# Feed-forward down projection computed in token-major form without the transpose back, with the last half-chunk's FFN operands moved into idle key slots and the tail reordered

A Trainium2 kernel in raw Bass, reviewed for correctness before it was run.

## The reference

~~~python
import numpy as np
import jax
import jax.numpy as jnp
def _softmax(x, axis=-1):
    return jax.nn.softmax(x, axis=axis)
def _gelu(x):
    return jax.nn.gelu(x, approximate=True)
def _silu(x):
    return jax.nn.silu(x)
def _sigmoid(x):
    return jax.nn.sigmoid(x)
def _layernorm(x, axis=-1, eps=1e-05):
    m = jnp.mean(x, axis=axis, keepdims=True)
    v = jnp.var(x, axis=axis, keepdims=True)
    return (x - m) / jnp.sqrt(v + eps)
def _scatter_add(tgt, idx, src, axis=0):
    return tgt.at[idx].add(src)
def _segment_sum(src, seg, n):
    return jax.ops.segment_sum(src, seg, n)
kernel_name = 'mk_seq_preln_d1_jaxref_r8_7f64cf'
def setup_inputs(seed: int=0):
    np.random.seed(seed)
    _w = jnp.asarray
    def _L0_attn_setup():
        import jax, jax.numpy as jnp
        import numpy as np
        B, S, D, H = (2, 256, 256, 16)
        HD = D // H
        def _alibi_slopes(num_heads):
            ratio = 2.0 ** (-8.0 / num_heads)
            return ratio ** jnp.arange(1, num_heads + 1, dtype=jnp.float32)
        key = jax.random.key(seed)
        ks = jax.random.split(key, 9)
        sd = 1.0 / np.sqrt(D)
        inp = {'x': jax.random.normal(ks[0], (B, S, D), dtype=jnp.float32)}
        for i, name in enumerate(['Wq', 'Wk', 'Wv', 'Wo']):
            inp[name] = jax.random.normal(ks[1 + i], (D, D), dtype=jnp.float32) * sd
        for i, name in enumerate(['bq', 'bk', 'bv', 'bo']):
            inp[name] = jax.random.normal(ks[5 + i], (D,), dtype=jnp.float32) * 0.02
        return inp
    _L0_attn_in = _L0_attn_setup()
    def _L0_ffn_setup():
        import jax, jax.numpy as jnp
        import numpy as np
        EPS = 1e-08
        def _quantize(w):
            gamma = jnp.mean(jnp.abs(w))
            return jnp.clip(jnp.round(w / (gamma + EPS)), -1.0, 1.0)
        def _bitlinear(x, w):
            return jnp.matmul(x, _quantize(w).T)
        key = jax.random.key(seed)
        k1, k2, k3, k4 = jax.random.split(key, 4)
        d, h = (256, 704)
        x = jax.random.normal(k1, (4, 256, d), dtype=jnp.float32)
        w1 = jax.random.normal(k2, (h, d), dtype=jnp.float32)
        w2 = jax.random.normal(k3, (h, d), dtype=jnp.float32)
        w3 = jax.random.normal(k4, (d, h), dtype=jnp.float32)
        return {'x': x, 'w1': w1, 'w2': w2, 'w3': w3}
    _L0_ffn_in = _L0_ffn_setup()
    _d = {'L0_attn_x': _L0_attn_in['x'], 'L0_attn_Wq': _L0_attn_in['Wq'], 'L0_attn_bq': _L0_attn_in['bq'], 'L0_attn_Wk': _L0_attn_in['Wk'], 'L0_attn_bk': _L0_attn_in['bk'], 'L0_attn_Wv': _L0_attn_in['Wv'], 'L0_attn_bv': _L0_attn_in['bv'], 'L0_attn_Wo': _L0_attn_in['Wo'], 'L0_attn_bo': _L0_attn_in['bo'], 'L0_ffn_w1': _L0_ffn_in['w1'], 'L0_ffn_w2': _L0_ffn_in['w2'], 'L0_ffn_w3': _L0_ffn_in['w3']}
    _x0 = _d['L0_attn_x']
    _d['L0_attn_x'] = jax.random.normal(jax.random.fold_in(jax.random.key(seed), 1), (1, 2048, 256), dtype=_x0.dtype)
    del _x0
    return _d
def reference(L0_attn_x, L0_attn_Wq, L0_attn_bq, L0_attn_Wk, L0_attn_bk, L0_attn_Wv, L0_attn_bv, L0_attn_Wo, L0_attn_bo, L0_ffn_w1, L0_ffn_w2, L0_ffn_w3):
    def _L0_attn_ref(x, Wq, bq, Wk, bk, Wv, bv, Wo, bo):
        import jax, jax.numpy as jnp
        import numpy as np
        B, S, D, H = (2, 256, 256, 16)
        HD = D // H
        def _alibi_slopes(num_heads):
            ratio = 2.0 ** (-8.0 / num_heads)
            return ratio ** jnp.arange(1, num_heads + 1, dtype=jnp.float32)
        b, s, d = x.shape
        def proj(W, bias):
            return (x @ W + bias).reshape(b, s, H, HD).transpose(0, 2, 1, 3)
        q, k, v = (proj(Wq, bq), proj(Wk, bk), proj(Wv, bv))
        scores = jnp.einsum('bhqd,bhkd->bhqk', q, k) / jnp.sqrt(jnp.float32(HD))
        distances = jnp.arange(1 - s, 1, dtype=jnp.float32)
        bias = _alibi_slopes(H)[None, :, None, None] * distances[None, None, None, :]
        scores = scores + bias
        causal = jnp.tril(jnp.ones((s, s), dtype=bool))[None, None]
        scores = jnp.where(causal, scores, jnp.finfo(scores.dtype).min)
        attn = jax.nn.softmax(scores, axis=-1)
        ctx = jnp.einsum('bhqk,bhkd->bhqd', attn, v)
        ctx = ctx.transpose(0, 2, 1, 3).reshape(b, s, d)
        return ctx @ Wo + bo
    def _L0_ffn_ref(x, w1, w2, w3):
        import jax, jax.numpy as jnp
        import numpy as np
        EPS = 1e-08
        def _quantize(w):
            gamma = jnp.mean(jnp.abs(w))
            return jnp.clip(jnp.round(w / (gamma + EPS)), -1.0, 1.0)
        def _bitlinear(x, w):
            return jnp.matmul(x, _quantize(w).T)
        x1 = _bitlinear(x, w1)
        x2 = _bitlinear(x, w2)
        hidden = jax.nn.sigmoid(x1) * x2
        return _bitlinear(hidden, w3)
    x = L0_attn_x
    x = x + _L0_attn_ref(_layernorm(x, axis=-1), L0_attn_Wq, L0_attn_bq, L0_attn_Wk, L0_attn_bk, L0_attn_Wv, L0_attn_bv, L0_attn_Wo, L0_attn_bo)
    x = x + _L0_ffn_ref(_layernorm(x, axis=-1), L0_ffn_w1, L0_ffn_w2, L0_ffn_w3)
    return x
_drawn_inputs = setup_inputs
def setup_inputs(seed=0):
    import zlib
    import numpy as np
    out = dict(_drawn_inputs(seed))
    spreads = {}
    factors = {'L0_attn_bq': 6.572, 'L0_attn_bk': 8.0}
    for name, (base, spread) in spreads.items():
        noise = np.random.default_rng([zlib.crc32(name.encode()), seed]).standard_normal(out[name].shape)
        drawn = base * np.exp(spread * noise) if base else spread * noise
        out[name] = jnp.asarray(drawn.astype(out[name].dtype))
    for name, factor in factors.items():
        out[name] = (out[name] * factor).astype(out[name].dtype)
    return out
~~~

## The kernel before

This version passed the check below.

Parts that the change does not touch are left out, as marked.

~~~python
import concourse.bass as bass
from concourse import mybir
from contextlib import ExitStack
def preln_layer(nc, x, Wq, bq, Wk, bk, Wv, bv, Wo, bo, w1, w2, w3, alibi, out):
    F32, F32R, BF16 = mybir.dt.float32, mybir.dt.float32r, mybir.dt.bfloat16
    ALU = mybir.AluOpType
    ACT = mybir.ActivationFunctionType
    AX = mybir.AxisListType
    _, T, D = x.shape
    FH = w1.shape[0]
    H = 16
    HD = D // H
    P = 128
    CH = 512
    NCH = T // CH
    TPC = CH // P
    G = 4
    NHG = H // G
    KT = D // P
    FT = (FH + P - 1) // P
    FROWS = [min(P, FH - i * P) for i in range(FT)]
    HALF = CH // 2
    EPS = 1e-5
    QEPS = 1e-8
    NEG = -3.0e38
    VW = HD + 1
    R_ALIBI = 4 * HD
    R_MAX = 96
    R_END = R_MAX + 2
    KSLOTS, QSLOTS, PSLOTS = 8, 3, 7
    SBANKS, MBANKS = 3, 3
    K_DMAS, Q_DMAS, PART_DMAS = 2, 3, 2 * (P // (G * HD))
    units = [(c, hg) for c in range(NCH) for hg in range(NHG)]
    NU = len(units)
    n_steps = [TPC * (c + 1) for c, _ in units]
    first_step = [sum(n_steps[:u]) for u in range(NU + 1)]
    NS = first_step[NU]
# ... lines 38 to 48 left out
    LOADS_AT, TURNS_AT = 7, 9
# ... lines 50 to 65 left out
    for s in range(NS):
        bank_use += [("turn", *use) for use in step_turns[s]]
        bank_use += [("swap", step_swap[s])] if step_swap[s] else []
    use_no = {x: i for i, x in enumerate(bank_use)}
    turns_to = [0]
    for use in bank_use:
        turns_to.append(turns_to[-1] + (use[0] == "turn"))
    def pre_groups(c):
        return ([("xT", c, k) for k in range(KT)] + [(w, c, m) for m in range(KT) for w in "kq"]
                + [("v", c, i) for i in range(TPC // 2)])
    weight_groups = [("w", i, k) for i in range(3) for k in range(2)]
    def post_groups(c):
        up = [[("up", c, h, m) for m in range(FT)] for h in range(2)]
        if c == NCH - 1:
            return ([("wo", c, 0), ("wo", c, 1), ("x2T", c, 0)] + up[0] + [("x2T", c, 1)] + up[1][0:1]
                    + [("down", c, 0)] + up[1][1:2] + [("back", c, 0)] + up[1][2:] + [("down", c, 1), ("back", c, 1)])
        return ([("wo", c, 0), ("wo", c, 1), None, None, ("x2T", c, 0)] + up[0]
                + [("x2T", c, 1), ("down", c, 0), up[1][0], ("back", c, 0)] + up[1][1:]
                + [None, ("down", c, 1), None, ("back", c, 1)])
    POST_AT = [None, 8, 8, 42]
    late = [("up", NCH - 2, 1, FT - 2), ("up", NCH - 2, 1, FT - 1), ("down", NCH - 2, 1), ("back", NCH - 2, 1)]
    side = [None] * NS
    for c in range(NCH):
        lst = pre_groups(c + 1) if c + 1 < NCH else []
        lst = lst + (weight_groups if c == 0 else [None] * (POST_AT[c] - len(lst)) + post_groups(c - 1))
        for i, g in enumerate(lst):
            if g and g not in late:
                side[phase0[c] + i] = g
    head_groups = pre_groups(0) + [("gamma",)]
    post = post_groups(NCH - 1)
    tail_groups = [("ctxT",), late[0], ("ctxB",), late[1], *post[0:2], late[2], post[2], late[3], *post[3:]]
    order = head_groups + [g for g in side if g] + tail_groups
    number = {g: i for i, g in enumerate(order)}
    READS_LAST = {"gamma": "v", "ctxT": "v", "ctxB": "a", "xT": "a", "k": "a", "q": "a", "v": "v", "w": "v", "wo": "v",
                  "x2T": "v", "up": "v", "down": "a", "back": "v"}
    NHEAD, NTAIL0 = len(head_groups), len(order) - len(tail_groups)
    bank_of, prev_user, emptied = [], [], []
    last = {}
    for i, g in enumerate(order):
        b = i % (1 + SBANKS) if i < NHEAD else (i - NTAIL0) % (1 + SBANKS) if i >= NTAIL0 else 0
        bank_of.append(b)
        prev_user.append(last.get(b))
        last[b] = i
        e = READS_LAST[g[0]]
        emptied.append((e, 1 + sum(READS_LAST[q[0]] == e for q in order[:i])))
    LN_AT = {0: 10, 1: 20, 2: -9, 3: -9}
    splits = [g for g in order if g[0] in "kq"]
    split_no = {g: i for i, g in enumerate(splits)}
    halves = [g for g in order if g[0] in ("x2T", "up")]
    half_no = {g: i for i, g in enumerate(halves)}
    TERN_STEPS = range(0, 6)
    ups = [g for g in order if g[0] == "up"]
    up_no = {g: i for i, g in enumerate(ups)}
    parts = nc.dram_tensor("parts", (2, NCH, NHG, 2, HD, G, CH), F32, kind="Internal").ap()
    alibi_parts = nc.dram_tensor("alibi_parts", (2, H, T), F32, kind="Internal").ap()
    rden_dram = nc.dram_tensor("rden_dram", (NCH, H, CH), F32, kind="Internal").ap()
    ctx_dram = nc.dram_tensor("ctx_dram", (NCH, NHG, G, 32, CH), F32, kind="Internal").ap()
    es = ExitStack()
    with es:
        def sb(name, shape, dt=F32):
            return es.enter_context(nc.sbuf_tensor(name, shape, dt))
        def sem(name):
            return es.enter_context(nc.semaphore(name))
# ... lines 129 to 135 left out
        w1T, w2T = sb("w1T", [P, KT, FH], F32R), sb("w2T", [P, KT, FH], F32R)
        w3T = sb("w3T", [P, FT, D], F32R)
        qk_f = sb("qk_f", [P, CH])
        qk_hl = sb("qk_hl", [P, 2, 2, CH])
        ctx_raw = sb("ctx_raw", [P, CH])
        work = sb("work", [P, 5120])
        ctx_c = work[:, 0:1024].rearrange("p (m n) -> p m n", m=KT)
        den_c = work[:, 1024:2048].rearrange("p (m n) -> p m n", m=KT)
        xn2 = work[:, 1024:2048].rearrange("p (t n) -> p t n", t=TPC)
        x1 = work[:, 2048:3072].rearrange("p (t n) -> p t n", t=TPC)
        ctx_n = qk_f[:, :].rearrange("p (t n) -> p t n", t=TPC)
        th = work[:, 3072:3584].rearrange("p (i n) -> p i n", i=2)
        hid = work[:, 3584:4096].rearrange("p (i n) -> p i n", i=2)
        yT = work[:, 4096:4608].rearrange("p (m n) -> p m n", m=KT)
        fin = work[:, 4608:5120].rearrange("p (t n) -> p t n", t=2)
        w_at = [0, KT * FH + KT * FH // 2 + FT * D // 2]
        w_rows = [vals[:, T // P // 2:T // P, :, :].rearrange("p t h w -> p (t h w)")[:, 0:FT * D]
                  .rearrange("p (t n) -> p t n", n=D),
                  work[:, w_at[1]:w_at[1] + FT * D].rearrange("p (t n) -> p t n", n=D),
                  work[:, 0:KT * FH].rearrange("p (t n) -> p t n", n=FH)]
        t_at = [0, KT * FH, KT * FH + FT * D // 2]
        tern_v = [work[:, t_at[0]:t_at[0] + FT * D // 2].bitcast(BF16).rearrange("p (t n) -> p t n", n=D),
                  work[:, t_at[1]:t_at[1] + FT * D // 2].bitcast(BF16).rearrange("p (t n) -> p t n", n=D),
                  work[:, t_at[2]:t_at[2] + KT * FH // 2].bitcast(BF16).rearrange("p (t n) -> p t n", n=FH)]
        flat = probs[:, :, :].rearrange("p a n -> p (a n)")
        al = flat[:, 4 * CH:4 * CH + 3 * H * T // P].rearrange("p (a n) -> p a n", a=3)
        ones = flat[:, 6 * CH:6 * CH + P]
        w_abs = flat[:, 0:FT * D]
        x2T = sb("x2T", [P, 2, KT, HALF], F32R)
        hT = sb("hT", [P, 2, FT, HALF], F32R)
# ... lines 166 to 179 left out
        rstd = sb("rstd", [P, TPC])
        pm = sb("pm", [P, 2, G * TPC, NCH])
        nm = sb("nm", [P, G * TPC])
        dens = sb("dens", [P, H * CH // P])
        mT = sb("mT", [G * TPC, 2, P])
        pS = es.enter_context(nc.psum_tensor("pS", [P, SBANKS, CH], F32))
        pO = es.enter_context(nc.psum_tensor("pO", [P, CH], F32))
        pM = es.enter_context(nc.psum_tensor("pM", [P, MBANKS, CH], F32))
        pW = es.enter_context(nc.psum_tensor("pW", [P, CH], F32))
        def x1_of(c):
            return x1 if c < NCH - 1 else xin[:, :, :]
        def bank(g):
            b = bank_of[number[g]]
            return pW[:, :] if b == 0 else pS[:, b - 1, :]
        x_in = sem("x_in")
        w_in = sem("w_in")
        raw_in = sem("raw_in")
        al_in = sem("al_in")
        al_out = sem("al_out")
        x1_in = sem("x1_in")
        xlast_in = sem("xlast_in")
# ... lines 201 to 254 left out
        def den_rows(c):
            return P if c < NCH - 1 else P - P // NHG
        def need_side(eng, g):
            eng.wait_ge(side_ready, number[g] + 1)
        def need_empty(eng, g):
            e, n = emptied[number[g]]
            eng.wait_ge(side_a if e == "a" else side_v, n)
        @block.sync
        def _(sp):
            def load_x(c):
                if c >= 1:
                    need_side(sp, ("xT", c - 1, KT - 1))
                sp.dma_start(xin[:, :, :], x[0, c * CH:(c + 1) * CH, :].rearrange("(t p) d -> p t d", p=P))\
                    .then_inc(x_in, 16)
            def load_x1(c):
                if c == 0:
                    need_side(sp, weight_groups[-1])
                elif c < NCH - 1:
                    need_empty(sp, ("back", c - 1, 1))
                else:
                    need_side(sp, ("xT", c, KT - 1))
                sp.dma_start(x1_of(c), x[0, c * CH:(c + 1) * CH, :].rearrange("(t p) d -> p t d", p=P))\
                    .then_inc(x1_in if c < NCH - 1 else xlast_in, 16)
            def store_parts(g):
                i = split_no[g]
                w = 0 if g[0] == "q" else 1
                sp.wait_ge(split_ok, i + 1)
                for part in range(2):
                    for a in range(P // (G * HD)):
                        sp.dma_start(parts[w, g[1], g[2] * (P // (G * HD)) + a, part, :, :, :]
                                     .rearrange("d h n -> h d n"),
                                     qk_hl[a * G * HD:(a + 1) * G * HD, i % 2, part, :])\
                            .then_inc(parts_out[i % 2], 16)
            def parts_there(w, c, hg):
# ... lines 289 to 320 left out
            def load_m(v):
                sp.wait_ge(mT_ok, v + 1)
                for part in range(2):
                    sp.dma_start(qst[R_MAX + part:R_MAX + part + 1, v % QSLOTS, :, :].bitcast(F32)
                                 .rearrange("o h (t n) -> o (h t) n", n=P),
                                 mT[:, part, :]).then_inc(m_in, 16)
            def store_ctx(u):
                sp.wait_ge(ctx_saved, u + 1)
# ... lines 329 to 333 left out
            def load_ctx(c):
                sp.wait_ge(ctx_out, 16 * (NHG * (c + 1) - (c == NCH - 1)))
                need_side(sp, ("wo", c - 1, 1) if c >= 1 else weight_groups[-1])
                by_head = ctx_dram[c, :, :, :, :].rearrange("g h r n -> (g h) r n")
# ... lines 338 to 344 left out
            def spread_rden(c):
# ... lines 346 to 348 left out
                    .then_inc(rden_out, 16)
                sp.wait_ge(rden_out, 16 * (c + 1))
                if c >= 1:
                    need_side(sp, ("x2T", c - 1, 1))
                for m in range(KT):
                    r, h0 = ctx_rows(c, m), m * P // HD
                    rows = rden_dram[c, h0:h0 + r // HD, :].rearrange("h (a n) -> h a n", a=1)
                    sp.dma_start(den_c[0:r, m, :], rows.to_broadcast([r // HD, HD, CH])).then_inc(ctx_in, 16)
            def store_out(c, h):
                need_empty(sp, ("back", c, h))
                t0 = c * CH + h * HALF
                sp.dma_start(out[0, t0:t0 + HALF, :].rearrange("(t p) d -> p t d", p=P), fin)\
                    .then_inc(out_done, 16)
            load_x(0)
            sp.dma_start(al[:, 0, :], alibi).then_inc(al_in, 16)
            for dst, src in ((wk_s, Wk), (wq_s, Wq), (wv_s, Wv), (wo_s, Wo)):
                sp.dma_start(dst[:, :, :], src.rearrange("(k p) n -> p k n", p=P)).then_inc(w_in, 16)
            for dst, src in ((bq_raw, bq), (bias_k, bk)):
                sp.dma_start(dst[:, :], src.rearrange("(m p) -> p m", p=P), allow_slow_non_contiguous=True)\
# ... lines 368 to 372 left out
            FF = (FT - 1) * P
            for i, w in enumerate((w1, w2)):
                sp.dma_start(w_rows[i][:, 0:FT - 1, :], w[0:FF, :].rearrange("(t p) n -> p t n", p=P))\
                    .then_inc(raw_in, 16)
                sp.dma_start(w_rows[i][0:FH - FF, FT - 1, :], w[FF:FH, :]).then_inc(raw_in, 16)
            sp.dma_start(w_rows[2], w3.rearrange("(t p) n -> p t n", p=P)).then_inc(raw_in, 16)
            sp.wait_ge(vself, 2)
            for part in range(2):
                sp.dma_start(alibi_parts[part, :, :].rearrange("h (i n) -> (h i) n", n=H * T // P),
                             al[:, 1 + part, :]).then_inc(al_out, 16)
            load_x(1)
            sp.wait_ge(al_out, 32)
# ... lines 385 to 404 left out
            for v in range(2, NU):
                c = units[v][0]
                s = first_step[v - QSLOTS + 1] - 1 if v >= QSLOTS else 0
                if c >= 1:
                    s = max(s, phase0[c - 1] + LOADS_AT)
                q_at.setdefault(s, []).append(v)
            for s, (u, j) in enumerate(steps):
                c, hg = units[u]
                ph = s - phase0[c]
                g = side[s - 1] if s else None
                if g and g[0] in "kq":
                    store_parts(g)
                if g and g[0] == "back":
                    store_out(g[1], g[2])
                for n in k_at.get(s, []):
                    load_k(n)
                for v in q_at.get(s, []):
                    load_q(v)
                if step_swap[s]:
                    load_m(step_swap[s])
                if j == 0 and u >= 1:
                    store_ctx(u - 1)
                if ph == 1 and c >= 1:
                    load_ctx(c - 1)
                    load_x1(c - 1)
                    if c == NCH - 1:
                        load_x1(c)
                if ph == 3 and c + 2 < NCH:
                    load_x(c + 2)
                if ph == 4 and c >= 1:
                    spread_rden(c - 1)
                if u == NU - 1 and j == 1:
                    load_ctx(c)
                if u == NU - 1 and j == 6:
                    spread_rden(c)
            for g in tail_groups:
                if g[0] == "back":
                    store_out(g[1], g[2])
            sp.wait_ge(out_done, 16 * 2 * NCH)
        @block.gpsimd
        def _(pool):
            chain = [0]
            def link(ins):
                chain[0] += 1
                ins.then_inc(pself, 1)
                pool.wait_ge(pself, chain[0])
            link(nc.gpsimd.memset(mhalf[:, :], -0.5))
            for i in range(2):
                ins = nc.gpsimd.memset(w_rows[i][FROWS[FT - 1]:P, FT - 1, :], 0.0)
            ins.then_inc(pad_ok, 1)
            pool.wait_ge(pad_ok, 1)
# ... lines 456 to 463 left out
            link(nc.gpsimd.affine_select(out=maskb[:, :], in_=maskb[:, :], compare_op=ALU.is_ge, fill=NEG,
                                         base=0, pattern=[[1, P]], channel_multiplier=-1))
            nc.gpsimd.memset(ones, 1.0).then_inc(const_ok, 1)
            pool.wait_ge(const_ok, 1)
            def power(n, t0=0, t1=TPC):
                pool.wait_ge(var_ok, n)
                nc.gpsimd.tensor_tensor(rstd[:, t0:t1], ve[:, t0:t1], mhalf[:, t0:t1], ALU.pow).then_inc(rstd_ok, 1)
                pool.wait_ge(rstd_ok, n)
            def add_bo(c):
                if c < NCH - 1:
                    pool.wait_ge(x1_in, 16 * (c + 1))
                else:
                    pool.wait_ge(xlast_in, 16)
                for t in range(TPC):
                    ins = nc.gpsimd.tensor_tensor(x1_of(c)[:, t, :], x1_of(c)[:, t, :], bo_b[:, :], ALU.add)
                    ins.then_inc(xb_ok, 1)
                    pool.wait_ge(xb_ok, TPC * c + t + 1)
            def lo_part(g):
                i, m, rows = up_no[g], g[3], FROWS[g[3]]
                pool.wait_ge(hid_ok, i + 1)
                nc.gpsimd.tensor_tensor(hT[0:rows, 1, m, :], hid[0:rows, i % 2, :],
                                        hT[0:rows, 0, m, :].bitcast(F32), ALU.subtract).then_inc(lo_ok, 1)
                pool.wait_ge(lo_ok, i + 1)
            def key_rows(n):
                nc.gpsimd.memset(kst[R_ALIBI:R_END, n, :, :].bitcast(F32), 1.0).then_inc(k_rows, 1)
                pool.wait_ge(k_rows, n + 1)
            def query_rows(n):
                link(nc.gpsimd.memset(qst[R_ALIBI:R_MAX, n, :, :].bitcast(F32), 0.0))
                nc.gpsimd.memset(qst[R_ALIBI:R_ALIBI + 2, n, :, :].bitcast(F32), 1.0).then_inc(q_rows, 1)
                pool.wait_ge(q_rows, n + 1)
            def split_lo(g):
                i = split_no[g]
                need_empty(pool, g)
                hi, lo = qk_hl[:, i % 2, 0, :], qk_hl[:, i % 2, 1, :]
                nc.gpsimd.tensor_tensor(lo.bitcast(F32R), qk_f[:, :], hi, ALU.subtract).then_inc(split_ok, 1)
                pool.wait_ge(split_ok, i + 1)
            key_rows(0)
# ... lines 501 to 532 left out
        def _(act):
            def side_op(g):
                kind = g[0]
                if kind == "xT":
                    need_side(act, g)
                    if g[1] >= 1:
                        need_side(act, ("v", g[1] - 1, 1))
                    nc.scalar.activation(xnT[:, g[2], :], bank(g), ACT.Copy).then_inc(side_a, 1)
                elif kind in "kq":
                    need_side(act, g)
                    i = split_no[g]
                    if i >= 1:
                        act.wait_ge(split_ok, i)
                    if i >= 2:
                        act.wait_ge(parts_out[i % 2], PART_DMAS * 16 * (i // 2))
                    b, sc = (bias_k, 1.0) if kind == "k" else (bias_q, HD ** -0.5)
                    nc.scalar.activation(qk_f[:, :], bank(g), ACT.Identity, bias=b[:, g[2]:g[2] + 1], scale=sc)
                    nc.scalar.activation(qk_hl[:, i % 2, 0, :].bitcast(F32R), bank(g), ACT.Identity,
                                         bias=b[:, g[2]:g[2] + 1], scale=sc).then_inc(side_a, 1)
                elif kind == "ctxB":
                    need_side(act, g)
                    act.wait_ge(ctx_ok, NCH)
                    nc.scalar.activation(ctx_c[P - G * HD:P, KT - 1, :], bank(g)[P - G * HD:P, :], ACT.Copy)\
                        .then_inc(side_a, 1)
                elif kind == "x2T":
                    need_side(act, g)
                    if g[2] == 1 or g[1] >= 1:
                        need_side(act, ("up", g[1] - 1 + g[2], 1 - g[2], FT - 1))
                    nc.scalar.activation(x2T[:, 0, :, :], bank(g).rearrange("p (k n) -> p k n", k=KT), ACT.Copy)\
                        .then_inc(half_a, 1)
                elif kind == "up":
                    i, rows = up_no[g], FROWS[g[3]]
                    need_side(act, g)
                    if i >= 2:
                        act.wait_ge(hid_ok, i - 1)
                    nc.scalar.activation(th[0:rows, i % 2, :], bank(g)[0:rows, 0:HALF], ACT.Tanh, scale=0.5)\
                        .then_inc(half_a, 1)
                elif kind == "down":
                    need_side(act, g)
                    if g[2] == 1 or g[1] >= 1:
                        need_side(act, ("back", g[1] - 1 + g[2], 1 - g[2]))
                    nc.scalar.activation(yT, bank(g).rearrange("p (m n) -> p m n", m=KT), ACT.Copy, scale=0.5)\
                        .then_inc(side_a, 1)
            def exps(s, h):
                u, j = steps[s]
                n = G * s + h
                q0 = diag(u, j)
                act.wait_ge(scores_ready, n + 1)
                if n >= PSLOTS:
                    act.wait_ge(pv_done, n - PSLOTS + 1)
                nc.scalar.activation(probs[:, n % PSLOTS, q0:CH], pS[:, n % SBANKS, q0:CH], ACT.Exp)\
                    .then_inc(probs_ready, 1)
            def save_ctx(u):
                act.wait_ge(pv_done, G * first_step[u + 1])
                if u >= 1:
                    act.wait_ge(ctx_out, 16 * u)
                nc.scalar.activation(ctx_raw[:, :], pO[:, :], ACT.Copy).then_inc(ctx_saved, 1)
            act.wait_ge(w_in, 128)
            nc.scalar.mul(bias_q[:, :], bq_raw[:, :], HD ** -0.5).then_inc(wsum_ok, 1)
            act.wait_ge(wsum_ok, 1)
            for g in head_groups:
                if g[0] in ("xT", "k", "q"):
                    side_op(g)
            act.wait_ge(raw_in, 80)
            for i in range(3):
                act.wait_ge(wsum_ok, i + 1)
                wr = w_rows[i].rearrange("p t n -> p (t n)")
                nc.scalar.activation(w_abs[:, 0:wr.shape[1]], wr, ACT.Abs, accum_out=wsum[:, i:i + 1])\
# ... lines 601 to 612 left out
        def _(pe):
            def side_group(g):
# ... lines 615 to 658 left out
                elif kind == "wo":
# ... lines 660 to 662 left out
                    for i in range(2):
                        t = 2 * g[2] + i
                        for m in range(KT):
                            ins = pe.matmul(w[:, i * D:(i + 1) * D], ctx_c[:, m, t * P:(t + 1) * P], wo_s[:, m, :],
                                            start=m == 0, stop=m == KT - 1)
                elif kind == "x2T":
                    pe.wait_ge(xn2_ok, g[1] + 1 + (g[2] if g[1] == NCH - 1 else 0))
                    for k in range(KT):
                        for i in range(2):
                            ins = pe.transpose(w[:, k * HALF + i * P:k * HALF + (i + 1) * P],
                                               xn2[:, 2 * g[2] + i, k * P:(k + 1) * P], ident[:, :])
                elif kind == "up":
                    need_empty(pe, ("x2T", g[1], g[2]))
                    m, r = g[3], FROWS[g[3]]
                    for i, wT in enumerate((w1T, w2T)):
                        for k in range(KT):
                            for part in range(2):
                                ins = pe.matmul(w[0:r, i * HALF:(i + 1) * HALF], wT[:, k, m * P:m * P + r],
                                                x2T[:, part, k, :], start=k == 0 and part == 0,
                                                stop=k == KT - 1 and part == 1)
                elif kind == "down":
                    for m in range(KT):
                        for f, r in enumerate(FROWS):
                            if m == 0:
                                pe.wait_ge(lo_ok, up_no[("up", g[1], g[2], f)] + 1)
                            for part in range(2):
                                ins = pe.matmul(w[:, m * HALF:(m + 1) * HALF], w3T[0:r, f, m * P:(m + 1) * P],
                                                hT[0:r, part, f, :], start=f == 0 and part == 0,
                                                stop=f == FT - 1 and part == 1)
                elif kind == "back":
                    need_empty(pe, ("down", g[1], g[2]))
                    for i in range(2):
                        for m in range(KT):
                            ins = pe.transpose(w[:, i * D + m * P:i * D + (m + 1) * P], yT[:, m, i * P:(i + 1) * P],
                                               ident[:, :])
                ins.then_inc(side_ready, 1)
            def max_turn(u, k):
                i, h, t = turn_of(u, k)
                c = units[u][0]
                if k == 0:
                    pe.wait_ge(q_in[u % QSLOTS], Q_DMAS * 16 * (u // QSLOTS + 1))
                n = piece0[u] + i
                if h == 0 and t == 0:
                    pe.wait_ge(k_in[n % KSLOTS], K_DMAS * 16 * (n // KSLOTS + 1))
                x = ("turn", u, k)
                need_max_bank(pe, x)
                N = CH if i < c else (t + 1) * P
                pe.matmul(max_bank(x)[:, 0:N], qst[0:R_MAX, u % QSLOTS, h, t * P:(t + 1) * P],
                          kst[0:R_MAX, n % KSLOTS, h, 0:N], start=True, stop=True).then_inc(max_ready, 1)
            def swap_max(u):
                x = ("swap", u)
                need_max_bank(pe, x)
                pe.wait_ge(nm_ok, u + 1)
                pe.transpose(max_bank(x)[0:G * TPC, 0:P], nm[:, :], ident[:, :]).then_inc(max_ready, 1)
            def scores(s, h):
                u, j = steps[s]
# ... lines 719 to 768 left out
        def _(dve):
# ... lines 770 to 781 left out
            def var_eps(t0=0, t1=TPC):
                nc.vector.tensor_scalar(ve[:, t0:t1], mv[:, t0:t1, 1], EPS, None, ALU.add).then_inc(var_ok, 1)
            def normalise(dst, src, n, t0=0, t1=TPC):
                dve.wait_ge(rstd_ok, n)
# ... lines 786 to 789 left out
            def side_op(g):
                kind = g[0]
                if kind == "v":
                    need_side(dve, g)
                    t0 = g[1] * TPC + 2 * g[2]
                    for t in range(2):
                        ins = nc.vector.tensor_tensor(vals[:, t0 + t, :, 0:HD],
                                                      bank(g)[:, t * D:(t + 1) * D].rearrange("p (h d) -> p h d", h=H),
                                                      bv_b[:, :].rearrange("p (h d) -> p h d", h=H), ALU.add)
                    ins.then_inc(side_v, 1)
                elif kind == "w":
                    need_side(dve, g)
                    if g[1] < 2:
                        dst, n = (w1T, w2T)[g[1]][:, g[2], :], FH
                        nc.vector.tensor_scalar(dst, bank(g).bitcast(BF16)[:, 0:n], -1.0, None, ALU.add)\
                            .then_inc(side_v, 1)
                    else:
                        a = 3 * g[2]
# ... lines 808 to 810 left out
                        if full == 2:
                            r = FROWS[FT - 1]
                            ins = nc.vector.tensor_scalar(w3T[0:r, FT - 1, :], src[0:r, 2, :], -1.0, None, ALU.add)
                        ins.then_inc(side_v, 1)
                elif kind == "wo":
                    need_side(dve, g)
# ... lines 817 to 820 left out
                    nc.vector.tensor_tensor(rows[:, t0:t0 + 2, :], bank(g).rearrange("p (t n) -> p t n", t=2),
                                            rows[:, t0:t0 + 2, :], ALU.add).then_inc(side_v, 1)
                    need_empty(dve, g)
                    variances(rows, t0, t0 + 2)
                    if g[1] == NCH - 1:
                        var_eps(t0, t0 + 2)
                    elif g[2] == 1:
                        var_eps()
                elif kind == "ctxT":
                    need_side(dve, g)
                    src = bank(g).rearrange("p (x r) -> p x r", r=32)
                    link(nc.vector.reciprocal(rd[:, :], src[:, :, HD]))
                    for t in range(TPC):
                        by_head = rd[:, t * G:(t + 1) * G].rearrange("p (h o) -> p h o", o=1)
                        ins = nc.vector.tensor_tensor(ctx_n[:, t, P - G * HD:P].rearrange("p (h d) -> p h d", h=G),
                                                      src[:, t * G:(t + 1) * G, 0:HD],
                                                      by_head.to_broadcast([P, G, HD]), ALU.mult)
                    ins.then_inc(side_v, 1)
                elif kind == "x2T":
                    dve.wait_ge(half_a, half_no[g] + 1)
                    nc.vector.tensor_tensor(x2T[:, 1, :, :], bank(g).rearrange("p (k n) -> p k n", k=KT),
                                            x2T[:, 0, :, :].bitcast(F32), ALU.subtract).then_inc(side_v, 1)
                elif kind == "up":
                    i, m, rows = up_no[g], g[3], FROWS[g[3]]
                    dve.wait_ge(half_a, half_no[g] + 1)
                    if i >= 2:
                        dve.wait_ge(lo_ok, i - 1)
                    nc.vector.scalar_tensor_tensor(out=hid[0:rows, i % 2, :], in0=th[0:rows, i % 2, :], scalar=1.0,
                                                   in1=bank(g)[0:rows, HALF:CH], op0=ALU.add, op1=ALU.mult)\
                        .then_inc(side_v, 1)
                    need_empty(dve, g)
                    if m == 0 and i >= FT:
                        prev = ups[i - 1]
                        need_side(dve, ("down", prev[1], prev[2]))
                    nc.vector.tensor_copy(hT[0:rows, 0, m, :], hid[0:rows, i % 2, :]).then_inc(hid_ok, 1)
                elif kind == "back":
                    need_side(dve, g)
                    n = 2 * g[1] + g[2]
                    if n:
                        dve.wait_ge(out_done, 16 * n)
                    nc.vector.tensor_tensor(fin, bank(g).rearrange("p (t n) -> p t n", t=2),
                                            x1_of(g[1])[:, 2 * g[2]:2 * g[2] + 2, :], ALU.add).then_inc(side_v, 1)
            def lo_part(g):
                i, m, rows = up_no[g], g[3], FROWS[g[3]]
                dve.wait_ge(hid_ok, i + 1)
                dve.wait_ge(lo_ok, i)
                nc.vector.tensor_tensor(hT[0:rows, 1, m, :], hid[0:rows, i % 2, :],
                                        hT[0:rows, 0, m, :].bitcast(F32), ALU.subtract).then_inc(lo_ok, 1)
            def max_turn(u, k):
                i, h, t = turn_of(u, k)
                x = ("turn", u, k)
                bank = max_bank(x)
                if k == 0 and u >= 2:
                    dve.wait_ge(nm_ok, u - 1)
                dve.wait_ge(max_ready, use_no[x] + 1)
                dst = pm[:, u % 2, h * TPC + t, i:i + 1]
                if i < units[u][0]:
                    nc.vector.tensor_reduce(dst, bank, AX.X, ALU.max).then_inc(max_free, 1)
                else:
                    sc = bank[:, 0:(t + 1) * P]
                    nc.vector.tensor_tensor_reduce(out=sc, in0=sc, in1=mask[:, CH - (t + 1) * P:CH], scale=1.0,
                                                   scalar=NEG, op0=ALU.add, op1=ALU.max, accum_out=dst)\
                        .then_inc(max_free, 1)
# ... lines 884 to 889 left out
            def split_max(u):
# ... lines 891 to 895 left out
                link(nc.vector.tensor_copy(mT[:, 0, :].bitcast(F32R), m))
                nc.vector.tensor_tensor(mT[:, 1, :].bitcast(F32R), m, mT[:, 0, :], ALU.subtract).then_inc(mT_ok, 1)
            def invert(c):
                dve.wait_ge(den_in, 16 * (c + 1))
                n = den_rows(c)
                nc.vector.reciprocal(dens[0:n, :], dens[0:n, :]).then_inc(rden_ok, 1)
            def norm_ctx(c):
                dve.wait_ge(ctx_in, 16 * 2 * KT * (c + 1))
                if c < NCH - 1:
                    nc.vector.tensor_tensor(ctx_c, ctx_c, den_c, ALU.mult).then_inc(ctx_ok, 1)
                else:
                    n = P - G * HD
                    nc.vector.tensor_tensor(ctx_c[:, 0:KT - 1, :], ctx_c[:, 0:KT - 1, :], den_c[:, 0:KT - 1, :],
                                            ALU.mult)
                    nc.vector.tensor_tensor(ctx_c[0:n, KT - 1, :], ctx_c[0:n, KT - 1, :], den_c[0:n, KT - 1, :],
                                            ALU.mult).then_inc(ctx_ok, 1)
            dve.wait_ge(al_in, 16)
            link(nc.vector.tensor_copy(al[:, 1, :].bitcast(F32R), al[:, 0, :]))
# ... lines 914 to 936 left out
            link(nc.vector.tensor_scalar(thr[:, 0, 0:3], thr[:, 1, 0:3], 0.5, None, ALU.mult))
            nc.vector.tensor_scalar(thr[:, 1, 0:3], thr[:, 0, 0:3], -1.0, None, ALU.mult).then_inc(side_v, 1)
            need_empty(dve, g)
            rstds = 2
            for s, (u, j) in enumerate(steps):
# ... lines 942 to 947 left out
                if s in TERN_STEPS:
# ... lines 949 to 954 left out
                    else:
                        dve.wait_ge(gt_ok, n + 1)
                        nc.vector.scalar_tensor_tensor(out=tern_v[i], in0=w_rows[i], scalar=thr[:, 1, i:i + 1],
                                                       in1=tern_v[i], op0=ALU.is_ge, op1=ALU.add).then_inc(tern_ok, 1)
                if s == TERN_STEPS[-1] + 1:
                    dve.wait_ge(tern_ok, 3)
# ... lines 961 to 985 left out
            for g in tail_groups:
                side_op(g)
                if g[0] == "wo":
                    rstds += 1
                    normalise(xn2, x1_of(g[1]), rstds, 2 * g[2], 2 * g[2] + 2).then_inc(xn2_ok, 1)
                if g[0] == "up":
                    lo_part(g)
_INS = ["L0_attn_x", "L0_attn_Wq", "L0_attn_bq", "L0_attn_Wk", "L0_attn_bk", "L0_attn_Wv", "L0_attn_bv",
# ... lines 994 to 1000 left out
def kernel(**inputs):
# ... lines 1002 to 1007 left out
    for name in _INS:
        a = _np.ascontiguousarray(inputs[name])
        arrays[f"in_{name}"] = a
        args.append(nc.dram_tensor(f"in_{name}", a.shape, _mybir.dt.from_np(a.dtype), kind="ExternalInput").ap())
    table = _alibi_table(16, inputs["L0_attn_x"].shape[1])
    arrays["alibi"] = table
    args.append(nc.dram_tensor("alibi", table.shape, _mybir.dt.float32, kind="ExternalInput").ap())
    shape = inputs["L0_attn_x"].shape
    args.append(nc.dram_tensor("out_0", shape, _mybir.dt.float32, kind="ExternalOutput").ap())
# ... lines 1017 to 1020 left out
~~~

## The change

The down projection now uses the hidden activations as the stationary operand and the ternary `w3T` as the moving one, so tokens land on partitions and the `back` transposes, `yT` and the ScalarE evacuation all disappear. VectorE applies the factor 0.5 and the residual in one `scalar_tensor_tensor` into `fin`. For the last half-chunk, `x2T` and `hT` get second copies inside key slots that the last unit does not use. The tail can then start the second half's transposes and up projections before the first half has finished.

~~~diff
--- before.py
+++ after.py
@@ -76,15 +76,14 @@
     weight_groups = [("w", i, k) for i in range(3) for k in range(2)]
     def post_groups(c):
         up = [[("up", c, h, m) for m in range(FT)] for h in range(2)]
         if c == NCH - 1:
-            return ([("wo", c, 0), ("wo", c, 1), ("x2T", c, 0)] + up[0] + [("x2T", c, 1)] + up[1][0:1]
-                    + [("down", c, 0)] + up[1][1:2] + [("back", c, 0)] + up[1][2:] + [("down", c, 1), ("back", c, 1)])
+            return ([("wo", c, 0), ("wo", c, 1), ("x2T", c, 0)] + up[0][:2] + [("x2T", c, 1)] + up[0][2:]
+                    + up[1][:2] + [("down", c, 0)] + up[1][2:] + [("down", c, 1)])
         return ([("wo", c, 0), ("wo", c, 1), None, None, ("x2T", c, 0)] + up[0]
-                + [("x2T", c, 1), ("down", c, 0), up[1][0], ("back", c, 0)] + up[1][1:]
-                + [None, ("down", c, 1), None, ("back", c, 1)])
+                + [("x2T", c, 1), ("down", c, 0)] + up[1] + [None, None, ("down", c, 1)])
     POST_AT = [None, 8, 8, 42]
-    late = [("up", NCH - 2, 1, FT - 2), ("up", NCH - 2, 1, FT - 1), ("down", NCH - 2, 1), ("back", NCH - 2, 1)]
+    late = [("up", NCH - 2, 1, FT - 2), ("up", NCH - 2, 1, FT - 1), ("down", NCH - 2, 1)]
     side = [None] * NS
     for c in range(NCH):
         lst = pre_groups(c + 1) if c + 1 < NCH else []
         lst = lst + (weight_groups if c == 0 else [None] * (POST_AT[c] - len(lst)) + post_groups(c - 1))
@@ -92,13 +91,13 @@
             if g and g not in late:
                 side[phase0[c] + i] = g
     head_groups = pre_groups(0) + [("gamma",)]
     post = post_groups(NCH - 1)
-    tail_groups = [("ctxT",), late[0], ("ctxB",), late[1], *post[0:2], late[2], post[2], late[3], *post[3:]]
+    tail_groups = [("ctxT",), late[0], ("ctxB",), late[1], *post[0:2], late[2], *post[2:]]
     order = head_groups + [g for g in side if g] + tail_groups
     number = {g: i for i, g in enumerate(order)}
     READS_LAST = {"gamma": "v", "ctxT": "v", "ctxB": "a", "xT": "a", "k": "a", "q": "a", "v": "v", "w": "v", "wo": "v",
-                  "x2T": "v", "up": "v", "down": "a", "back": "v"}
+                  "x2T": "v", "up": "v", "down": "v"}
     NHEAD, NTAIL0 = len(head_groups), len(order) - len(tail_groups)
     bank_of, prev_user, emptied = [], [], []
     last = {}
     for i, g in enumerate(order):
@@ -145,9 +144,8 @@
         x1 = work[:, 2048:3072].rearrange("p (t n) -> p t n", t=TPC)
         ctx_n = qk_f[:, :].rearrange("p (t n) -> p t n", t=TPC)
         th = work[:, 3072:3584].rearrange("p (i n) -> p i n", i=2)
         hid = work[:, 3584:4096].rearrange("p (i n) -> p i n", i=2)
-        yT = work[:, 4096:4608].rearrange("p (m n) -> p m n", m=KT)
         fin = work[:, 4608:5120].rearrange("p (t n) -> p t n", t=2)
         w_at = [0, KT * FH + KT * FH // 2 + FT * D // 2]
         w_rows = [vals[:, T // P // 2:T // P, :, :].rearrange("p t h w -> p (t h w)")[:, 0:FT * D]
                   .rearrange("p (t n) -> p t n", n=D),
@@ -187,8 +185,15 @@
         pM = es.enter_context(nc.psum_tensor("pM", [P, MBANKS, CH], F32))
         pW = es.enter_context(nc.psum_tensor("pW", [P, CH], F32))
         def x1_of(c):
             return x1 if c < NCH - 1 else xin[:, :, :]
+        spare = kst[:, 0:4, :, :].rearrange("p a h n -> p (a h n)")
+        x2T_last = spare[:, 0:2 * KT * HALF].rearrange("p (a k n) -> p a k n", a=2, k=KT)
+        hT_last = spare[:, 2 * KT * HALF:(2 * KT + 2 * FT) * HALF].rearrange("p (a f n) -> p a f n", a=2, f=FT)
+        def x2T_of(g):
+            return x2T_last if g[1:3] == (NCH - 1, 1) else x2T[:, :, :, :]
+        def hT_of(g):
+            return hT_last if g[1:3] == (NCH - 1, 1) else hT[:, :, :, :]
         def bank(g):
             b = bank_of[number[g]]
             return pW[:, :] if b == 0 else pS[:, b - 1, :]
         x_in = sem("x_in")
@@ -269,9 +274,9 @@
             def load_x1(c):
                 if c == 0:
                     need_side(sp, weight_groups[-1])
                 elif c < NCH - 1:
-                    need_empty(sp, ("back", c - 1, 1))
+                    need_empty(sp, ("down", c - 1, 1))
                 else:
                     need_side(sp, ("xT", c, KT - 1))
                 sp.dma_start(x1_of(c), x[0, c * CH:(c + 1) * CH, :].rearrange("(t p) d -> p t d", p=P))\
                     .then_inc(x1_in if c < NCH - 1 else xlast_in, 16)
@@ -354,9 +359,9 @@
                     r, h0 = ctx_rows(c, m), m * P // HD
                     rows = rden_dram[c, h0:h0 + r // HD, :].rearrange("h (a n) -> h a n", a=1)
                     sp.dma_start(den_c[0:r, m, :], rows.to_broadcast([r // HD, HD, CH])).then_inc(ctx_in, 16)
             def store_out(c, h):
-                need_empty(sp, ("back", c, h))
+                need_empty(sp, ("down", c, h))
                 t0 = c * CH + h * HALF
                 sp.dma_start(out[0, t0:t0 + HALF, :].rearrange("(t p) d -> p t d", p=P), fin)\
                     .then_inc(out_done, 16)
             load_x(0)
@@ -413,9 +418,9 @@
                 ph = s - phase0[c]
                 g = side[s - 1] if s else None
                 if g and g[0] in "kq":
                     store_parts(g)
-                if g and g[0] == "back":
+                if g and g[0] == "down":
                     store_out(g[1], g[2])
                 for n in k_at.get(s, []):
                     load_k(n)
                 for v in q_at.get(s, []):
@@ -437,9 +442,9 @@
                     load_ctx(c)
                 if u == NU - 1 and j == 6:
                     spread_rden(c)
             for g in tail_groups:
-                if g[0] == "back":
+                if g[0] == "down":
                     store_out(g[1], g[2])
             sp.wait_ge(out_done, 16 * 2 * NCH)
         @block.gpsimd
         def _(pool):
@@ -480,10 +485,10 @@
                     pool.wait_ge(xb_ok, TPC * c + t + 1)
             def lo_part(g):
                 i, m, rows = up_no[g], g[3], FROWS[g[3]]
                 pool.wait_ge(hid_ok, i + 1)
-                nc.gpsimd.tensor_tensor(hT[0:rows, 1, m, :], hid[0:rows, i % 2, :],
-                                        hT[0:rows, 0, m, :].bitcast(F32), ALU.subtract).then_inc(lo_ok, 1)
+                nc.gpsimd.tensor_tensor(hT_of(g)[0:rows, 1, m, :], hid[0:rows, i % 2, :],
+                                        hT_of(g)[0:rows, 0, m, :].bitcast(F32), ALU.subtract).then_inc(lo_ok, 1)
                 pool.wait_ge(lo_ok, i + 1)
             def key_rows(n):
                 nc.gpsimd.memset(kst[R_ALIBI:R_END, n, :, :].bitcast(F32), 1.0).then_inc(k_rows, 1)
                 pool.wait_ge(k_rows, n + 1)
@@ -555,25 +560,19 @@
                     nc.scalar.activation(ctx_c[P - G * HD:P, KT - 1, :], bank(g)[P - G * HD:P, :], ACT.Copy)\
                         .then_inc(side_a, 1)
                 elif kind == "x2T":
                     need_side(act, g)
-                    if g[2] == 1 or g[1] >= 1:
+                    if g[1] < NCH - 1 and g[2] + g[1] >= 1 or g[1] == NCH - 1 and g[2] == 0:
                         need_side(act, ("up", g[1] - 1 + g[2], 1 - g[2], FT - 1))
-                    nc.scalar.activation(x2T[:, 0, :, :], bank(g).rearrange("p (k n) -> p k n", k=KT), ACT.Copy)\
+                    nc.scalar.activation(x2T_of(g)[:, 0, :, :], bank(g).rearrange("p (k n) -> p k n", k=KT), ACT.Copy)\
                         .then_inc(half_a, 1)
                 elif kind == "up":
                     i, rows = up_no[g], FROWS[g[3]]
                     need_side(act, g)
                     if i >= 2:
                         act.wait_ge(hid_ok, i - 1)
                     nc.scalar.activation(th[0:rows, i % 2, :], bank(g)[0:rows, 0:HALF], ACT.Tanh, scale=0.5)\
                         .then_inc(half_a, 1)
-                elif kind == "down":
-                    need_side(act, g)
-                    if g[2] == 1 or g[1] >= 1:
-                        need_side(act, ("back", g[1] - 1 + g[2], 1 - g[2]))
-                    nc.scalar.activation(yT, bank(g).rearrange("p (m n) -> p m n", m=KT), ACT.Copy, scale=0.5)\
-                        .then_inc(side_a, 1)
             def exps(s, h):
                 u, j = steps[s]
                 n = G * s + h
                 q0 = diag(u, j)
@@ -677,25 +676,19 @@
                     for i, wT in enumerate((w1T, w2T)):
                         for k in range(KT):
                             for part in range(2):
                                 ins = pe.matmul(w[0:r, i * HALF:(i + 1) * HALF], wT[:, k, m * P:m * P + r],
-                                                x2T[:, part, k, :], start=k == 0 and part == 0,
+                                                x2T_of(g)[:, part, k, :], start=k == 0 and part == 0,
                                                 stop=k == KT - 1 and part == 1)
                 elif kind == "down":
-                    for m in range(KT):
+                    for i in range(2):
                         for f, r in enumerate(FROWS):
-                            if m == 0:
+                            if i == 0:
                                 pe.wait_ge(lo_ok, up_no[("up", g[1], g[2], f)] + 1)
                             for part in range(2):
-                                ins = pe.matmul(w[:, m * HALF:(m + 1) * HALF], w3T[0:r, f, m * P:(m + 1) * P],
-                                                hT[0:r, part, f, :], start=f == 0 and part == 0,
+                                ins = pe.matmul(w[:, i * D:(i + 1) * D], hT_of(g)[0:r, part, f, i * P:(i + 1) * P],
+                                                w3T[0:r, f, :], start=f == 0 and part == 0,
                                                 stop=f == FT - 1 and part == 1)
-                elif kind == "back":
-                    need_empty(pe, ("down", g[1], g[2]))
-                    for i in range(2):
-                        for m in range(KT):
-                            ins = pe.transpose(w[:, i * D + m * P:i * D + (m + 1) * P], yT[:, m, i * P:(i + 1) * P],
-                                               ident[:, :])
                 ins.then_inc(side_ready, 1)
             def max_turn(u, k):
                 i, h, t = turn_of(u, k)
                 c = units[u][0]
@@ -837,10 +830,10 @@
                                                       by_head.to_broadcast([P, G, HD]), ALU.mult)
                     ins.then_inc(side_v, 1)
                 elif kind == "x2T":
                     dve.wait_ge(half_a, half_no[g] + 1)
-                    nc.vector.tensor_tensor(x2T[:, 1, :, :], bank(g).rearrange("p (k n) -> p k n", k=KT),
-                                            x2T[:, 0, :, :].bitcast(F32), ALU.subtract).then_inc(side_v, 1)
+                    nc.vector.tensor_tensor(x2T_of(g)[:, 1, :, :], bank(g).rearrange("p (k n) -> p k n", k=KT),
+                                            x2T_of(g)[:, 0, :, :].bitcast(F32), ALU.subtract).then_inc(side_v, 1)
                 elif kind == "up":
                     i, m, rows = up_no[g], g[3], FROWS[g[3]]
                     dve.wait_ge(half_a, half_no[g] + 1)
                     if i >= 2:
@@ -848,25 +841,26 @@
                     nc.vector.scalar_tensor_tensor(out=hid[0:rows, i % 2, :], in0=th[0:rows, i % 2, :], scalar=1.0,
                                                    in1=bank(g)[0:rows, HALF:CH], op0=ALU.add, op1=ALU.mult)\
                         .then_inc(side_v, 1)
                     need_empty(dve, g)
-                    if m == 0 and i >= FT:
+                    if m == 0 and i >= FT and g[1:3] != (NCH - 1, 1):
                         prev = ups[i - 1]
                         need_side(dve, ("down", prev[1], prev[2]))
-                    nc.vector.tensor_copy(hT[0:rows, 0, m, :], hid[0:rows, i % 2, :]).then_inc(hid_ok, 1)
-                elif kind == "back":
+                    nc.vector.tensor_copy(hT_of(g)[0:rows, 0, m, :], hid[0:rows, i % 2, :]).then_inc(hid_ok, 1)
+                elif kind == "down":
                     need_side(dve, g)
                     n = 2 * g[1] + g[2]
                     if n:
                         dve.wait_ge(out_done, 16 * n)
-                    nc.vector.tensor_tensor(fin, bank(g).rearrange("p (t n) -> p t n", t=2),
-                                            x1_of(g[1])[:, 2 * g[2]:2 * g[2] + 2, :], ALU.add).then_inc(side_v, 1)
+                    nc.vector.scalar_tensor_tensor(out=fin, in0=bank(g).rearrange("p (t n) -> p t n", t=2), scalar=0.5,
+                                                   in1=x1_of(g[1])[:, 2 * g[2]:2 * g[2] + 2, :],
+                                                   op0=ALU.mult, op1=ALU.add).then_inc(side_v, 1)
             def lo_part(g):
                 i, m, rows = up_no[g], g[3], FROWS[g[3]]
                 dve.wait_ge(hid_ok, i + 1)
                 dve.wait_ge(lo_ok, i)
-                nc.vector.tensor_tensor(hT[0:rows, 1, m, :], hid[0:rows, i % 2, :],
-                                        hT[0:rows, 0, m, :].bitcast(F32), ALU.subtract).then_inc(lo_ok, 1)
+                nc.vector.tensor_tensor(hT_of(g)[0:rows, 1, m, :], hid[0:rows, i % 2, :],
+                                        hT_of(g)[0:rows, 0, m, :].bitcast(F32), ALU.subtract).then_inc(lo_ok, 1)
             def max_turn(u, k):
                 i, h, t = turn_of(u, k)
                 x = ("turn", u, k)
                 bank = max_bank(x)
~~~

## The check

The check is the build for the chip, then a run in the instruction-level simulator with its race detector on. The run must end, and the outputs must be finite and agree with the reference within bounds. The ways it can end:

A. it passes
B. a data race: two accesses to the same memory (SBUF, PSUM or DRAM) that nothing orders, a PSUM bank conflict among them
C. a semaphore race: a wait that different increments can meet, or an increment or clear that is not ordered with a wait and can change what the wait sees
D. deadlock or hang: instructions wait on each other for ever, whether the build finds the cycle, the simulator stops, or the run times out
E. NaN or inf turns up in an output or on the way
F. wrong values: finite, but they differ from the reference by more than the check allows
G. a read of memory that was never written or still holds another tile's data, or an access out of bounds
H. the build refuses the kernel: no space, an operand or instruction that the hardware rules do not allow, or a check of the builder such as low-precision accumulation
I. the chip stops the program with an error

## The review, before the run

**New storage in `kst`.** This place carries the most risk.
- `x2T_last` takes 1024 columns of `spare` and `hT_last` takes 3072. Together they fill 4096 columns, which is exactly key slots 0 and 1 (2048 each).
- If each unit owns c+1 pieces, there are 40 pieces. Unit 14 owns pieces 32..35 (slots 0..3) and unit 15 owns 36..39 (slots 4..7). No key load reaches slots 0..3 after unit 14.
- ScalarE writes `x2T_last` after `need_side(act, g)` for a tail group. PE issues that group after all score and max matmuls. PE had itself waited on `k_in`, so the loads are ordered too.
- VectorE's writes to `hT_last` follow through `half_a`.
- Every element read is written first. The last f tile writes 64 rows and the matmul reads `[0:r]` with r = 64.
- The element type fits: `kst` is bitcast to F32 for memsets, and PE uses it directly beside `qst`.
- The partition count of `kst` is in left-out lines. It must be 128. At `R_END` = 98, the 128-partition activation would not match and the build would refuse.

**Waits dropped for group (3,1).**
- The `x2T` condition skips only (0,0) and (3,1). (3,0) still waits for `up(2,1,5)`.
- The `hT` reuse wait is now also skipped for (3,1), whose buffer is fresh. `up(3,0,0)` still waits for `down(2,1)`, which is tail index 6 against 8.
- `up(3,0,2..5)` run after `x2T(3,1)` but read the old `x2T`, because `x2T_of` selects by `g[1:3]`.

**Semaphore counts.**
- `READS_LAST["down"]` is now "v". VectorE increments `side_v` once per `down`, and ScalarE no longer increments `side_a` for it. The `emptied` counts follow from `order`, so they agree.
- `half_no` and `up_no` come from the same order. The ups keep (c, h, m) order, so `hid_ok` and `lo_ok` stay monotone.
- There are eight `down` groups, eight stores, and a final wait of 16·8.

**`fin` and `x1`.**
- VectorE waits `out_done` ≥ 16·n with n = 2c+h before rewriting `fin`. SP stores after `need_empty(sp, ("down", c, h))`.
- `load_x1(1)` and `load_x1(2)` wait for the previous chunk's `down(·,1)`, the last reader of `x1`. Chunk 3 lives in `xin`.

**Schedule bounds.**
- `post_groups` for early chunks now has 22 entries. Phase 1 needs 8+22 = 30 of 32 steps. Phase 3 needs 42+22 = 64 of 64.
- The entry at index 63 is `down(2,1)`, which is in `late`. SP's `side[s - 1]` therefore misses no store.

**Tail banks.** With four banks, `x2T(3,1)` (index 10) follows `down(2,1)` (6) in bank 2, and `down(3,0)` (17) follows `up(3,0,4)` (13) in bank 1. Each earlier user is emptied by VectorE earlier in its own program, so no cycle appears.

**Deadlock in the main loop.**
- VectorE now blocks on `down` two steps earlier than it did on `back`. PE's `down(c,0)` waits for `lo_ok` of the up two slots before it.
- In phase 1 this slot is step 20, the same as `LN_AT[1]`. A cycle would need Pool to run that `power` before the low part of the up at step 18. The unseen loop bodies leave a little doubt, but the spacing argues against it.

**Arithmetic.**
- `hT[0:r, part, f, i*P:(i+1)*P]` against `w3T[0:r, f, :]` gives 128 tokens × 256 features at columns i·D. That matches `fin`'s (t, n) view and x1 tiles 2h+i.
- `hid` is twice the gated product, and the 0.5 is now applied with the residual add.
- The two accumulation groups in one bank run one after the other. By the Trainium skill's PSUM page, a starting matmul clears only the written bits and not the data, so the finished first half survives.

**Stale names.** All shown uses of `back` and `yT` are gone.

The least trusted place is `spare = kst[:, 0:4, :, :]`, because its partition count and any aliasing are not visible.

Chances: A 0.82, B 0.04, C 0.01, D 0.04, E 0.01, F 0.02, G 0.01, H 0.05, I 0.00

Forecast: A

## The result

The version passed the check.

## Which parts matter

Each of these was run through the same check:

- the change without its part at lines 441 to 561 (from `if g[0] == "back":`) of the kernel before: deadlocked ("DeadlockException: Deadlock detected! / simulate(): machine quiescent with 7 timeline(s) still parked — deadlock: /   core 0 I-10243: parked on SemWait { wait: SyncWait { sync_type: semaphore, id: 124, ant_name: Some("half_a"), wait_mode: sem_ge_imm, wait_value: Some(46), wait_reg: None }, receive_overhead_ns: 7 }")
- the change without its part at lines 852 to 868 (from `if m == 0 and i >= FT:`) of the kernel before: deadlocked ("DeadlockException: Deadlock detected! / simulate(): machine quiescent with 9 timeline(s) still parked — deadlock: /   core 0 I-1382: parked on SemWait { wait: SyncWait { sync_type: semaphore, id: 144, ant_name: Some("scores_ready"), wait_mode: sem_ge_imm, wait_value: Some(151), wait_reg: None }, receive_overhead_ns: 4 }")

## Why

**The handover of `down` to VectorE is complete.** `READS_LAST` gives `"down": "v"`, and the new VectorE branch increments `side_v` once after reading the bank. ScalarE's branch, which incremented `side_a`, is gone. Counts and code therefore agree, and SP's `need_empty(sp, ("down", c, h))` can be met.

The run without the part at lines 852 to 868 shows the cost of losing that reader. That part holds the line that turns `elif kind == "back"` into `"down"`. Without it no engine empties the bank of a `down`.
- The first `down(0,0)` is entry 20 of phase 1: eight `pre_groups`, then `wo`, `wo`, two gaps, `x2T`, six ups, `x2T`.
- Chunk 0 has 4 units of 4 steps. If `phase0[1]` is 16, `down(0,0)` sits at step 36 and `up(0,1,0)` at step 37.
- Later in PE's order, `up(0,1,0)` needs the same bank emptied, which no engine will ever do.
- The reported wait is `scores_ready` at 151. From `act.wait_ge(scores_ready, n + 1)` with `n = G * s + h`, that is n = 150, step 37, head 2. This matches PE stopping at that side group. PE's exact interleaving is in lines left out.

**The weaker wait on `x2T(3,1)` is needed, as well as safe.** The new condition skips the wait for (3,1), which writes its own buffer through `x2T_of`. The run without lines 441 to 561 restores the old wait and stops with `half_a` at 46.
- `half_no` counts 14 groups per chunk. Numbers 42 to 45 are `x2T(3,0)`, `up(3,0,0)`, `up(3,0,1)` and `x2T(3,1)`, so the parked wait is VectorE's at `x2T(3,1)`, tail index 10.
- ScalarE, at the same group, would wait for `up(3,0,5)`, tail index 14.
- PE reaches index 14 later. It takes bank 14 % 4 = 2, whose previous user is index 10, so it waits for VectorE to empty `x2T(3,1)`. The three close a ring.

The same left-out part also puts ScalarE's `x2T` write and GpSimd's `lo_part` back on the shared tiles, which plays no part in the ring, and it loses the tail's `store_out`. That loss alone would starve `down(3,0)`, which waits `out_done` ≥ 96 when only five main-loop stores give 80. Since `down(3,0)` is index 17, the stop came first. The store effect on its own was not run.

**Operands of the last half-chunk.** `up(3,0,2..5)` run after `x2T(3,1)` and still read the old tile, because the matmul uses `x2T_of(g)`. `need_empty(pe, ("x2T", g[1], g[2]))` orders the new tile before `up(3,1,*)`. `hT_last` is fresh, so `g[1:3] != (NCH - 1, 1)` may skip the reuse wait. `up(3,0,0)` keeps its wait for `down(2,1)` at index 6. Sending (3,1) back to the shared `x2T` while skipping the wait would overwrite a tile that PE still reads (not run).

**`kst` as storage.** The two views fill 4096 columns, slots 0 and 1. In the pass, the race detector found no collision there. The piece mapping and the shape of `kst` are in lines left out.

**Layout and scale.** `hT_of(g)[0:r, part, f, i * P:(i + 1) * P]` against `w3T[0:r, f, :]` gives tokens by features, which is what `fin` holds. The 0.5 moved into the residual `scalar_tensor_tensor`. The two groups in a bank run in turn. By the Trainium skill's PSUM page, the second group's start clears written bits and leaves data, so the first half survives.

**Not settled.** Neither left-out run reaches `hT_last`, so no run isolates its waits.

## On a chip

No run on a chip is shown. The simulator pass leaves open how closely the FP32R products of the re-oriented down projection match on the real array, and whether the reordered tail is any faster; this rests on nothing shown.

## The review in hindsight

The forecast of A was right. What decided it was following the per-group counts and the tail order: "`READS_LAST["down"]` is now "v". VectorE increments `side_v` once per `down`", together with "The `x2T` condition skips only (0,0) and (3,1)". The two left-out runs each undo one of these places, with other lines beside it, and both deadlock.

One point is missing, which the forecast did not need. The review treated the dropped `x2T` wait only as a question of overwriting. Its tail-bank paragraph looked at who used a bank before `x2T(3,1)` (`down(2,1)` at index 6) and not at who uses it next. The next user is `up(3,0,5)` at index 14, and keeping the old wait would have closed a ring through it. The printed `tail_groups` and `(i - NTAIL0) % (1 + SBANKS)` show this. The omission did not affect the forecast.

The stated doubts about `kst` rested on left-out lines, and the pass closed them.

## What to carry to other kernels

When a change reorders groups that share rotating banks, recheck every existing wait that names a later group. A wait that was once only a reuse guard can become part of a ring once its target moves behind the waiter and the target, or a group issued before it, needs the waiter's own bank. When the last reader of a bank moves to another engine, check that the table of readers, the increment and every wait on the old name move together. Here the run that restored the old wait, with other lines, and the run that lost the new reader both ended in a deadlock.
